# A change to a kernel

A Trainium2 kernel in raw Bass. Each change is traced through the code before it is run; then its result is given, and at the end why.

## The inputs

From the reference program:

~~~python
kernel_name = 'mk_seq_preln_d1_jaxref_r4_f8d974'
~~~

The reference program's inputs, by name, type and shape:

~~~text
L0_attn_x: float32 [4, 1024, 256]
L0_attn_ln_g: float32 [256]
L0_attn_ln_b: float32 [256]
L0_attn_Wq: float32 [256, 1024]
L0_attn_Wk: float32 [256, 1024]
L0_attn_Wv: float32 [256, 1024]
L0_attn_Wo: float32 [1024, 256]
L0_ffn_w1: float32 [1024, 256]
L0_ffn_b1: float32 [1024]
L0_ffn_w2: float32 [256, 1024]
L0_ffn_b2: float32 [256]
~~~

## The kernel

This version passes the check below. Parts that the changes do not touch are left out, as marked.

~~~python
from contextlib import ExitStack
import concourse.bass as bass
from concourse import mybir
P = 128
ALU = mybir.AluOpType
ACT = mybir.ActivationFunctionType
F32 = mybir.dt.float32
F16 = mybir.dt.float16
BATCH, SEQ, DM = 4, 1024, 256
HEADS, HD, RANK = 16, 64, 8
CHUNK = P
CPB = SEQ // CHUNK
PAIRS_B = CPB // 2
NCH = BATCH * CPB
PAIRS = HEADS // 2
KT = DM // P
HALF = HD // 2
FF = 1024
FT = FF // P
BANK = 512
RIDGE, LN_EPS, SCALE, DECAY = 1e-4, 1e-5, 0.125, 0.9
GROUP = 4
LAG = PAIRS_B + 1
ALL_PAIRS = NCH // 2
CUTS = (1, LAG, LAG + 1, LAG + 2, ALL_PAIRS)
SWEEPS = [(0, 0), (0, 1), (1, 0), (0, 2), (1, 1), (0, 3), (1, 2), (1, 3)]
PROGRAM = [("project", 0), ("load", 0), ("sweep", 0, HALF), ("project", 1), ("load", 1), ("schur", 0), ("load", 2),
# ... lines 28 to 33 left out
PRODUCT_STEPS = (1, 2, 4, 5, 7, 8)
BESIDE = ALL_PAIRS - PAIRS_B
NZ_BANK, WR_BANK, OT_BANKS = (6, 0), (6, 1), ((7, 6), (3, 4))
SLOTS = {0: (0, 0, 0, 0), 4: (1, 1, 2, 0), 5: (1, 1, 2, 1), 6: (1, 1, 3, 1), 8: (1, 2, 3, 2)}
# ... lines 38 to 50 left out
def build(nc, x, ln_g, ln_b, Wq, Wk, Wv, Wo, w1, b1, w2, b2, out):
# ... lines 52 to 54 left out
    def scratch(name, shape):
        return nc.dram_tensor(name, shape, F32, kind="Internal").ap()
    xhat_d = scratch("xhat_d", [NCH, P, DM])
    res_d = scratch("res_d", [NCH, P, DM])
    gc_d = scratch("gc_d", [NCH, PAIRS, 2 * HD, 2 * HD])
    q_d = scratch("q_d", [NCH, P, PAIRS, P])
    schur_d = scratch("schur_d", [NCH, P, P])
    inv_d = [scratch(f"inv{k}_d", [NCH, PAIRS, 2, HALF, HALF]) for k in range(2)]
    z_d = scratch("z_d", [NCH, P, 2 * HD])
    yt_d = scratch("yt_d", [NCH, P, 2 * P])
    m_d = scratch("m_d", [2 * NCH, PAIRS, RANK, RANK])
    minv_d = scratch("minv_d", [2 * NCH, PAIRS, RANK, RANK])
    with ExitStack() as ctx:
        def sb(name, shape, dt=F32):
            return ctx.enter_context(nc.sbuf_tensor(name, shape, dt))
        def sem(name):
            return ctx.enter_context(nc.semaphore(name))
        bank = [ctx.enter_context(nc.psum_tensor(f"bank{n}", [P, BANK], F32)) for n in range(8)]
        wqkv = sb("wqkv", [P, 3, KT, HEADS * HD])
        wo = sb("wo", [P, PAIRS, DM])
        s1t = sb("s1t", [P, KT, FF], F16)
        s2t = sb("s2t", [P, FT, DM], F16)
        ident = sb("ident", [P, P])
        ident16 = sb("ident16", [P, P], F16)
        ones = sb("ones", [P, P])
        diag = sb("diag", [P, KT, P])
        gain = sb("gain", [P, KT])
        bias = sb("bias", [P, KT])
        b1c = sb("b1c", [P, FT])
        b2r = sb("b2r", [P, DM])
        alpha1 = sb("alpha1", [P, FT])
        alpha2 = sb("alpha2", [P, KT])
        alpha2r = sb("alpha2r", [P, DM])
        half_neg = sb("half_neg", [P, GROUP])
        work = sb("work", [P, 4, HALF * HALF])
        w1n = work[:, 0:2, :].rearrange("p a n -> p (a n)").rearrange("p (t d) -> p t d", d=DM)
        w2n = work[:, 2:4, :]
        early = sb("early", [P, 3 * 2 * GROUP * DM])
        xg, lng, hatg = (early[:, 2 * GROUP * DM * n:2 * GROUP * DM * (n + 1)].rearrange(
            "p (a k d) -> p a k d", a=2, k=GROUP) for n in range(3))
        stats = sb("stats", [P, GROUP, 6])
        mv = sb("mv", [P, GROUP, 2])
        mv2 = sb("mv2", [P, GROUP, 2])
        veps = sb("veps", [P, GROUP])
        veps2 = sb("veps2", [P, GROUP])
        rstd = sb("rstd", [P, GROUP])
        rstd2 = sb("rstd2", [P, GROUP])
        xh = sb("xh", [P, 2, DM])
        xnt = sb("xnt", [P, 2, KT, P])
        kv = sb("kv", [P, 2, 2, HEADS * HD])
        absw = kv[:, 0, 0, :]
        qt = sb("qt", [P, 2, PAIRS, P])
        gc = sb("gc", [P, 2, PAIRS, 2 * HD])
        gct = sb("gct", [P, 2, PAIRS, 2 * HD])
        gbd = sb("gbd", [P, 2, PAIRS, P])
        pbd = sb("pbd", [P, 2, PAIRS, P])
        sbd = sb("sbd", [P, 2, PAIRS, P])
        xs = sb("xs", [P, 2, 2, PAIRS // 2, HD])
        sch = sb("sch", [P, 2, 2 * HD])
        upper = sb("upper", [P, HALF, HALF])
        lower = sb("lower", [P, HALF, HALF])
        piv = sb("piv", [P, 1])
        prow = sb("prow", [P, HALF])
        outer = sb("outer", [P, 16 * 31 + 15 * 15])
        used = [0]
        def late(*dims):
            size = 1
            for n in dims:
                size *= n
            part = early[:, used[0]:used[0] + size]
            used[0] += size
            assert used[0] <= early.shape[1]
            return part.rearrange("p (a b) -> p a b", a=dims[0]) if len(dims) == 2 else part
        ysb, rsb, w2sb, r2sb, wt = (late(PAIRS, HD) for _ in range(5))
        tts = ysb.rearrange("p (a h) n -> p a (h n)", a=2)
        wbd = sb("wbd", [P, PAIRS, P])
        wbdt = late(PAIRS, P)
        we = sb("we", [P, PAIRS, 2 * RANK])
        y2bd = late(PAIRS // 4, P)
        zs = sb("zs", [P, 2, 2 * HD])
        yts = sb("yts", [P, 2, 2 * P])
        ms = sb("ms", [2 * RANK, 2, PAIRS * 2 * RANK])
        msw = sb("msw", [P, 2, RANK, RANK])
        zl = sb("zl", [2 * RANK, 2, PAIRS, HD])
        ytl = sb("ytl", [2 * RANK, 2, PAIRS, P])
        mbd = sb("mbd", [2 * RANK, 2, PAIRS, 2 * RANK])
        nz = sb("nz", [2 * RANK, PAIRS, HD])
        state = sb("state", [P, 2, PAIRS, P])
        ot = kv[:, 0, 0, :].rearrange("p (h r) -> p h r", h=PAIRS)
        ht = kv[:, 0, 1, :].rearrange("p (t r) -> p t r", t=FT)
        resl = late(2, DM)
        hsplit = sb("hsplit", [P, 2, FT, P], F16)
        x3split = sb("x3split", [P, 2, DM], F16)
        x2, x2b, x3, ysc = (late(DM) for _ in range(4))
        st3 = sb("st3", [P, 6])
        mv3 = sb("mv3", [P, 2])
        ve3 = sb("ve3", [P, 1])
        rs3 = sb("rs3", [P, 1])
        y3t = sb("y3t", [P, 2, KT, P], F16)
        yo = late(2, DM)
        consts_loaded = sem("consts_loaded")
        qkv_loaded = sem("qkv_loaded")
        ffw_loaded = sem("ffw_loaded")
        b2_loaded = sem("b2_loaded")
        zeroed = sem("zeroed")
        abs_done = sem("abs_done")
        alpha_done = sem("alpha_done")
        sign_done = sem("sign_done")
        diag_done = sem("diag_done")
        sgn_ready = sem("sgn_ready")
        sgn_copied = sem("sgn_copied")
        alpha_bcast = sem("alpha_bcast")
        alpha_row = sem("alpha_row")
        x_loaded = [sem(f"x_loaded{n}") for n in range(2)]
        ln_step = sem("ln_step")
        veps_ready = sem("veps_ready")
        rstd_ready = sem("rstd_ready")
        hat_ready = sem("hat_ready")
        ln_stored = [sem(f"ln_stored{g}") for g in range(NCH // GROUP)]
        xhat_loaded = [sem(f"xhat_loaded{n}") for n in range(2)]
        xnt_ready = sem("xnt_ready")
        xnt_copied = sem("xnt_copied")
        kvq_ready = sem("kvq_ready")
        kvq_copied = sem("kvq_copied")
        gc_ready = sem("gc_ready")
        gc_copied = sem("gc_copied")
        gc_stored = [sem(f"gc_stored{n}") for n in range(2)]
        q_stored = [sem(f"q_stored{n}") for n in range(2)]
        blocks_loaded = [sem(f"blocks_loaded{n}") for n in range(2)]
        t_ready = sem("t_ready")
        t_copied = sem("t_copied")
        eye_placed = sem("eye_placed")
        turned_ready, turned_copied = sem("turned_ready"), sem("turned_copied")
        schur_ready = sem("schur_ready")
        schur_copied = sem("schur_copied")
        schur_stored = [sem(f"schur_stored{n}") for n in range(2)]
        sweep_loaded = [sem(f"sweep_loaded{n}") for n in range(2)]
        swept = sem("swept")
        inverted = sem("inverted")
        mirrored = sem("mirrored")
        inv_stored = [sem(f"inv_stored{k}") for k in range(len(SWEEPS))]
        solve_loaded = [sem(f"solve_loaded{n}") for n in range(2)]
        y_ready, y_copied = sem("y_ready"), sem("y_copied")
        g1_ready, r1_done = sem("g1_ready"), sem("r1_done")
        w2_ready, w2_copied = sem("w2_ready"), sem("w2_copied")
        g2_ready, r2_done = sem("g2_ready"), sem("r2_done")
        w_ready, w_copied = sem("w_ready"), sem("w_copied")
        wbd_copied = sem("wbd_copied")
        wbdt_ready, wbdt_copied = sem("wbdt_ready"), sem("wbdt_copied")
        y2_ready, y2_copied = sem("y2_ready"), sem("y2_copied")
        z_ready, z_copied = sem("z_ready"), sem("z_copied")
        m_ready, m_copied = sem("m_ready"), sem("m_copied")
        yt_ready, yt_copied = sem("yt_ready"), sem("yt_copied")
        factors_stored = [sem(f"factors_stored{n}") for n in range(2)]
        m_loaded = sem("m_loaded")
        m_inverted = sem("m_inverted")
        minv_stored = [sem(f"minv_stored{n}") for n in range(BATCH)]
        apply_loaded = [sem(f"apply_loaded{n}") for n in range(2)]
        nz_ready, nz_copied = sem("nz_ready"), sem("nz_copied")
        wr_ready = sem("wr_ready")
        state_cleared = sem("state_cleared")
        state_done = sem("state_done")
        ot_ready, ot_copied = sem("ot_ready"), sem("ot_copied")
        wo_ready = sem("wo_ready")
        x2_done = sem("x2_done")
        x2b_done = sem("x2b_done")
        ln3_step = sem("ln3_step")
        ve3_ready, rs3_ready, x3_ready = sem("ve3_ready"), sem("rs3_ready"), sem("x3_ready")
        y3t_ready, y3t_copied = sem("y3t_ready"), sem("y3t_copied")
        h_ready, h_copied = sem("h_ready"), sem("h_copied")
        high_done, low_done = sem("high_done"), sem("low_done")
        ident16_done = sem("ident16_done")
        o_ready, scaled, o_done = sem("o_ready"), sem("scaled"), sem("o_done")
        out_stored = [sem(f"out_stored{n}") for n in range(2)]
        block = ctx.enter_context(nc.Block())
        def wait(eng, s, value):
            if isinstance(value, int) and value <= 0:
                return
            eng.wait_ge(s, value)
        def each_pair(eng, first, last, body):
            if first == 0:
                for par in range(2):
                    body(0, par)
                first = 1
            with eng.Fori(first, last) as i:
                for par in range(2):
                    body(i, par)
        def fused_pairs(eng, lo, hi, chunk):
            while lo < hi:
# ... lines 244 to 246 left out
                def pair(i):
                    for par in range(2):
                        chunk((i, par) if has_a else None, (i - LAG, par) if has_b else None,
                              ((i - LAG, 0) if has_b and par else (i - LAG - 1, 1) if has_e else None))
# ... lines 251 to 256 left out
        LAST = (ALL_PAIRS - 1, 1)
        @block.sync
        def _(sp):
# ... lines 260 to 266 left out
            sp.dma_start(wo[:], Wo.rearrange("(h p) d -> p h d", p=P)).then_inc(qkv_loaded, 16)
            sp.dma_start(b2r[:], b2.rearrange("(a d) -> a d", a=1).broadcast_to([P, DM])).then_inc(b2_loaded, 16)
            def store_gc(i, par):
                wait(sp, gc_copied, 2 * (2 * i + par + 1))
                sp.dma_start(gc_d[bass.ds(2 * i + par, 1)].rearrange("c h r n -> (c r) h n"), gc[:, par]
                             ).then_inc(gc_stored[par], 16)
            def store_q(i, par):
                wait(sp, kvq_copied, 6 * (2 * i + par + 1))
                sp.dma_start(q_d[bass.ds(2 * i + par, 1)].rearrange("a p h r -> (a p) h r"),
                             qt[:, par]).then_inc(q_stored[par], 16)
            def project(i, par, lead):
                c = 2 * i + par
                wait(sp, xnt_ready, c - 1)
                sp.dma_start(xh[:, par], xhat_d[bass.ds(c, 1)].rearrange("a p d -> (a p) d")).then_inc(xhat_loaded[par], 16)
                if not lead or par == 1:
                    if not lead:
                        store_gc(i - 1, par)
                    store_q(i if par else i - 1, 1 - par)
            def blocks(i, par, which, s):
                dst = (pbd, sbd)[which]
                for a in range(2):
                    lo = HD * a + HALF * which
                    sp.dma_start(dst[lo:lo + HALF, par, :, lo:lo + HALF],
                                 inv_d[which][bass.ds(2 * i + par, 1), :, a].rearrange("c h i j -> (c i) h j")
                                 ).then_inc(s, 16)
            def load_gram(i, par, s):
                src = gc_d[bass.ds(2 * i + par, 1)].rearrange("c h r n -> (c r) h n")
                sp.dma_start(gct[:, par], src).then_inc(s, 16)
                for a in range(2):
                    sl = slice(HD * a, HD * (a + 1))
                    sp.dma_start(gbd[sl, par, :, sl], src[sl, :, 0:HD]).then_inc(s, 16)
            def store_schur(i, par):
                wait(sp, schur_copied, 2 * i + par + 1)
                sp.dma_start(schur_d[bass.ds(2 * i + par, 1)].rearrange("c p n -> (c p) n"), sch[:, par]
                             ).then_inc(schur_stored[par], 16)
            def schur(i, par, lead):
                wait(sp, schur_ready, 2 * i + par - 1)
                sp.dma_start(gct[:, par, :, HALF:HD], gc_d[bass.ds(2 * i + par, 1), :, :, HALF:HD].rearrange(
                    "c h r n -> (c r) h n")).then_inc(blocks_loaded[par], 16)
                blocks(i, par, 0, blocks_loaded[par])
                if not lead or par == 1:
                    store_schur(i if par else i - 1, 1 - par)
            def solve(i, par):
                c = 2 * i + par
                wait(sp, w_ready, c - 1)
                wait(sp, r2_done, c - 1)
                load_gram(i, par, solve_loaded[par])
                blocks(i, par, 0, solve_loaded[par])
                blocks(i, par, 1, solve_loaded[par])
            def store_factors(i, par):
                c = 2 * i + par
                wait(sp, yt_copied, c + 1)
                sp.dma_start(yt_d[bass.ds(c, 1)].rearrange("a r n -> (a r) n"), yts[:, par]).then_inc(factors_stored[par], 16)
                wait(sp, z_copied, c + 1)
                sp.dma_start(z_d[bass.ds(c, 1)].rearrange("a r n -> (a r) n"), zs[:, par]).then_inc(factors_stored[par], 16)
                wait(sp, m_copied, c + 1)
                for a in range(2):
                    sl = slice(RANK * a, RANK * (a + 1))
                    sp.dma_start(m_d[bass.ds(2 * c + a, 1)].rearrange("a h r n -> (a r) h n"),
                                 ms[sl, par].rearrange("r (h n) -> r h n", h=PAIRS)[:, :, sl]).then_inc(factors_stored[par], 16)
# ... lines 327 to 343 left out
            def store_out(i, par):
                c = 2 * i + par
                wait(sp, o_done, c + 1)
                sp.dma_start(out_chunks[bass.ds(c, 1)].rearrange("a p d -> (a p) d"), yo[:, par]).then_inc(out_stored[par], 16)
# ... lines 348 to 374 left out
            def solve_inputs(n):
                if n % PAIRS_B == 0 and n < ALL_PAIRS:
                    for k in range(2):
                        sp.wait_ge(inv_stored[SWEEPS.index((k, n // PAIRS_B))], 64 if k else 16)
            def apply_inputs(n):
                if n >= LAG and (n - LAG) % PAIRS_B == 0:
                    sp.wait_ge(minv_stored[(n - LAG) // PAIRS_B], 16)
                    if n == LAG:
                        for m in range(2):
                            sp.wait_ge(q_stored[m], 16 * NCH // 2)
# ... lines 385 to 388 left out
                def loads(i, par, has_a, has_b):
                    if has_a:
                        solve(i, par)
                    if has_b:
                        load_apply(i - LAG, par)
                def stores(i, par, has_a, has_e):
                    if has_a:
                        store_factors(i, par)
                    if has_e:
                        store_out(*((i - LAG, 0) if par else (i - LAG - 1, 1)))
# ... lines 399 to 406 left out
                    def pair(i):
                        loads(i, 0, has_a, has_b)
                        if n > lo:
                            stores(i - 1, 1, n <= ALL_PAIRS, n - 1 >= LAG)
                        loads(i, 1, has_a, has_b)
                        stores(i, 0, has_a, n > LAG)
# ... lines 413 to 424 left out
                def loads(i, par):
                    solve(i, par)
                    c = 2 * (i + BESIDE) + par
                    wait(sp, xnt_ready, c - 1)
                    sp.dma_start(xh[:, par], xhat_d[bass.ds(c, 1)].rearrange("a p d -> (a p) d")).then_inc(xhat_loaded[par], 16)
                def stores(i, par, lead):
                    if not lead:
                        store_gc(*((i + BESIDE, 0) if par else (i + BESIDE - 1, 1)))
                    store_factors(i, par)
                    store_q(i + BESIDE, par)
# ... lines 435 to 469 left out
        def _(pool):
# ... lines 471 to 507 left out
            def finish(k):
# ... lines 509 to 518 left out
                pool.wait_ge(mirrored, 3 * k + 2)
                nc.gpsimd.tensor_tensor(upper[:], upper[:], lower[:], ALU.add).then_inc(mirrored, 1)
                pool.wait_ge(mirrored, 3 * k + 3)
                if which == 0:
# ... lines 523 to 530 left out
            def norm3(i, par):
                c = 2 * i + par
                wait(pool, ve3_ready, c + 1)
                nc.gpsimd.tensor_tensor(rs3[:], ve3[:], half_neg[:, 0:1], ALU.pow).then_inc(rs3_ready, 1)
            def small_load(b):
                for n in range(2):
                    pool.wait_ge(factors_stored[n], 64 * PAIRS_B * (b + 1))
                if b:
                    pool.wait_ge(minv_stored[b - 1], 16)
                pool.dma_start(msw[:, 0], m_d[2 * CPB * b:2 * CPB * (b + 1)].rearrange("c h i j -> (c h) i j")
                               ).then_inc(m_loaded, 16)
            def small_finish(b):
                pool.wait_ge(m_inverted, b + 1)
                pool.dma_start(minv_d[2 * CPB * b:2 * CPB * (b + 1)].rearrange("c h i j -> (c h) (i j)"),
                               msw[:, 0].rearrange("p i j -> p (i j)")).then_inc(minv_stored[b], 16)
            swept_so_far = [0] * len(SWEEPS)
            def advance(k, pivots):
                swept_so_far[k] += pivots
                if swept_so_far[k] == HALF:
                    finish(k)
            def norm(a, b, e):
                if b:
                    norm3(*b)
# ... lines 554 to 576 left out
        def _(act):
            act.wait_ge(ffw_loaded, 32)
            for t in range(FT):
                if t:
                    act.wait_ge(abs_done, t)
                nc.scalar.activation(absw[:, 0:DM], w1n[:, t], ACT.Abs, accum_out=alpha1[:, t:t + 1]).then_inc(abs_done, 1)
            for t in range(KT):
                act.wait_ge(abs_done, FT + t)
                nc.scalar.activation(absw, w2n[:, t], ACT.Abs, accum_out=alpha2[:, t:t + 1]).then_inc(abs_done, 1)
            act.wait_ge(abs_done, FT + KT)
            nc.scalar.activation(w1n, w1n, ACT.Sign).then_inc(sign_done, 1)
            nc.scalar.activation(w2n, w2n, ACT.Sign).then_inc(sign_done, 1)
            nc.scalar.mul(alpha1[:], alpha1[:], 1.0 / DM).then_inc(alpha_done, 1)
            nc.scalar.mul(alpha2[:], alpha2[:], 1.0 / FF).then_inc(alpha_done, 1)
            act.wait_ge(alpha_done, 2)
# ... lines 592 to 594 left out
            for n in range(8):
# ... lines 596 to 598 left out
                else:
                    dst = s2t[:, 2 * (n - 4):2 * (n - 3)].rearrange("p t d -> p (t d)")
                nc.scalar.copy(dst, bank[n][:]).then_inc(sgn_copied, 1)
            act.wait_ge(alpha_bcast, 1)
            nc.scalar.copy(alpha2r[:], bank[0][:, 0:DM]).then_inc(alpha_row, 1)
            nc.scalar.copy(ident16[:], ident[:]).then_inc(ident16_done, 1)
            act.wait_ge(consts_loaded, 48)
            def copy_gc(i, par):
                c = 2 * i + par
                wait(act, gc_stored[par], 16 * i)
                for j in range(2):
                    wait(act, gc_ready, 2 * c + j + 1)
                    nc.scalar.copy(gc[:, par, 4 * j:4 * j + 4].rearrange("p h n -> p (h n)"), bank[4 + j][:]
                                   ).then_inc(gc_copied, 1)
# ... lines 613 to 668 left out
            def chunk(a, b, e, step=lambda n: None):
                def flat(t):
                    return t.rearrange("p h n -> p (h n)")
# ... lines 672 to 679 left out
                def copy_nz():
                    wait(act, nz_ready, d + 1)
                    nc.scalar.mul(flat(nz[:]), bank[NZ_BANK[not a]][0:2 * RANK, :], -1.0).then_inc(nz_copied, 1)
                def gelu(n):
                    for t in range(4 * n, 4 * n + 4):
                        if t % 4 == 0:
                            wait(act, h_ready, 2 * f + n + 1)
                        nc.scalar.activation(ht[:, t], bank[6 + n][:, P * (t % 4):P * (t % 4 + 1)], ACT.Gelu,
                                             scale=alpha1[:, t:t + 1], bias=b1c[:, t:t + 1]).then_inc(h_copied, 1)
                def high(n):
                    act.wait_ge(h_copied, FT * f + 4 * n + 4)
                    nc.scalar.copy(hsplit[:, 0, 4 * n:4 * n + 4], ht[:, 4 * n:4 * n + 4]).then_inc(high_done, 1)
                if a:
                    wait(act, y_ready, c + 1)
# ... lines 694 to 750 left out
            def project_all(b):
                first, last = PAIRS_B * b, PAIRS_B * (b + 1)
                for par in range(2):
                    project(first, par, True)
                with act.Fori(first + 1, last) as i:
                    for par in range(2):
                        project(i, par, False)
                copy_gc(last - 1, 1)
# ... lines 759 to 775 left out
                    def beside(solved, attended, fed, lead=False):
                        i, par = solved
                        chunk(solved, None, None, lambda n: project_step(i + BESIDE, par, lead, n))
# ... lines 779 to 791 left out
        def _(dve):
            V = nc.vector
            dve.wait_ge(zeroed, 4)
            step = [0]
            def link(ins):
                step[0] += 1
                ins.then_inc(ln_step, 1)
            def settle():
                dve.wait_ge(ln_step, step[0])
            def statistics(src, moments, var_eps):
                for k in range(GROUP):
                    link(V.bn_stats(stats[:, k], src[:, k]))
                settle()
                for k in range(GROUP):
                    link(V.bn_aggr(moments[:, k], stats[:, k]))
                settle()
                V.tensor_scalar(var_eps, moments[:, :, 1], LN_EPS, None, ALU.add).then_inc(veps_ready, 1)
            for g in range(NCH // GROUP):
                n = g % 2
# ... lines 811 to 824 left out
                settle()
                V.tensor_tensor(lng[:, n], lng[:, n], xg[:, n], ALU.add).then_inc(hat_ready, 1)
            done = [0]
            def pivot(src, dst, size, strips, count, wait_first):
# ... lines 829 to 850 left out
            STRIPS = [(0, 16), (16, 31)]
            PER = 4 + 2 * len(STRIPS)
            def square(k, n):
                return work[:, 2 * (k % 2) + n, :].rearrange("p (i j) -> p i j", i=HALF)
            def begin(k):
                dve.wait_ge(sweep_loaded[k % 2], 16 * sum(4 if SWEEPS[m][0] else 1 for m in range(k % 2, k + 1, 2)))
                dg = work[:, 2 * (k % 2), 0:HALF * HALF:HALF + 1]
                V.tensor_scalar(dg, dg, RIDGE, None, ALU.add).then_inc(swept, 1)
                if k < 2:
                    V.memset(square(k, 1)[:], 0.0).then_inc(swept, 1)
                    done[0] += 1
                done[0] += 1
            pivoted = [0] * len(SWEEPS)
            def pivots_of(k, first, number, count):
                for t in range(number):
                    n = (first + t) % 2
                    pivot(square(k, n), square(k, 1 - n), HALF, STRIPS, count + t * PER, count + t * PER)
            def advance(k, number):
                pivoted[k] += number
                if pivoted[k] == HALF:
                    dve.wait_ge(swept, done[0])
                    V.tensor_copy(piv[:], piv[:]).then_inc(inverted, 1)
                    dve.wait_ge(inverted, k + 1)
            def sweep(k, number):
                if pivoted[k] == 0:
                    begin(k)
                base = done[0]
                with dve.Fori(0, number // 2) as t:
                    pivots_of(k, 0, 2, t * (2 * PER) + base)
                done[0] += number * PER
                advance(k, number)
            def small_sweep(b, half):
                a, z = msw[:, 0], msw[:, 1]
                strips = [(0, RANK - 1)]
                per = 4 + 2 * len(strips)
                if half == 0:
                    dve.wait_ge(m_loaded, 16 * (b + 1))
                    V.memset(z[:], 0.0).then_inc(swept, 1)
                    done[0] += 1
                for t in range(RANK // 2 * half, RANK // 2 * (half + 1)):
                    src, dst = (a, z) if t % 2 == 0 else (z, a)
                    pivot(src, dst, RANK, strips, done[0], done[0])
                    done[0] += per
                if half == 1:
                    dve.wait_ge(swept, done[0])
                    for r in range(1, RANK):
                        V.tensor_copy(a[:, r, 0:r], a[:, 0:r, r]).then_inc(swept, 1)
                    done[0] += RANK - 1
                    dve.wait_ge(swept, done[0])
                    V.tensor_copy(piv[:], piv[:]).then_inc(m_inverted, 1)
                    dve.wait_ge(m_inverted, b + 1)
            def chunk(a, b, e, slot):
                def banked(n, width):
                    return bank[n][:].rearrange("p (h n) -> p h n", n=width)
                if b:
                    j, q = b
                    d = 2 * j + q
                def decay():
                    wait(dve, wr_ready, d + 1)
                    for s in range(2):
                        sl = slice(HD * s, HD * (s + 1))
                        V.scalar_tensor_tensor(out=state[sl, q, :, sl], in0=state[sl, 1 - q, :, sl], scalar=DECAY,
                                               in1=banked(WR_BANK[not a], HD)[sl], op0=ALU.mult, op1=ALU.add
                                               ).then_inc(state_done, 1)
                if b and not a:
                    decay()
                if a:
                    i, par = a
                    c = 2 * i + par
                    wait(dve, g1_ready, c + 1)
                    V.tensor_tensor(rsb[:], banked(1, HD), gct[:, par, :, HD:2 * HD], ALU.add).then_inc(r1_done, 1)
                slot(0)
                if a:
                    wait(dve, g2_ready, c + 1)
                    V.tensor_tensor(r2sb[:], banked(1, HD), gct[:, par, :, HD:2 * HD], ALU.add).then_inc(r2_done, 1)
                if e:
                    f = 2 * e[0] + e[1]
                    for n in range(2):
                        wait(dve, high_done, 2 * f + n + 1)
                        V.tensor_tensor(hsplit[:, 1, 4 * n:4 * n + 4], ht[:, 4 * n:4 * n + 4], hsplit[:, 0, 4 * n:4 * n + 4],
                                        ALU.subtract).then_inc(low_done, 1)
                slot(1)
                if a and b:
                    decay()
                if e:
                    wait(dve, o_ready, f + 1)
                    V.tensor_tensor(ysc[:], bank[5][:, 0:DM], alpha2r[:], ALU.mult).then_inc(scaled, 1)
                    wait(dve, scaled, f + 1)
                    wait(dve, x2b_done, f + 1)
                    wait(dve, out_stored[e[1]], 16 * e[0])
                    V.tensor_tensor(yo[:, e[1]], ysc[:], x2b[:], ALU.add).then_inc(o_done, 1)
                slot(2)
                if b:
                    wait(dve, wo_ready, d + 1)
                    V.tensor_tensor(x2[:], bank[5][:, 0:DM], resl[:, q], ALU.add).then_inc(x2_done, 1)
                    wait(dve, x2_done, d + 1)
                    V.bn_stats(st3[:], x2[:]).then_inc(ln3_step, 1)
                    wait(dve, ln3_step, 4 * d + 1)
                    V.tensor_tensor(x2b[:], x2[:], b2r[:], ALU.add).then_inc(x2b_done, 1)
                    V.bn_aggr(mv3[:], st3[:]).then_inc(ln3_step, 1)
                    wait(dve, ln3_step, 4 * d + 2)
                    V.tensor_scalar(ve3[:], mv3[:, 1:2], LN_EPS, None, ALU.add).then_inc(ve3_ready, 1)
                    wait(dve, rs3_ready, d + 1)
                    for part in (x3[:], x3split[:, 0]):
                        V.tensor_scalar(part, x2[:], mv3[:, 0:1], rs3[:], ALU.subtract, ALU.mult).then_inc(ln3_step, 1)
                    wait(dve, ln3_step, 4 * d + 4)
                    V.tensor_tensor(x3split[:, 1], x3[:], x3split[:, 0], ALU.subtract).then_inc(x3_ready, 1)
                slot(3)
            def fused(lo, hi, k, number, small=None):
                if lo >= LAG and (lo - LAG) % PAIRS_B == 0:
                    b = (lo - LAG) // PAIRS_B
                    wait(dve, ot_ready, 2 * CPB * b)
                    V.memset(state[:, 1], 0.0).then_inc(state_cleared, 1)
                    dve.wait_ge(state_cleared, b + 1)
                if k is not None and pivoted[k] == 0:
                    begin(k)
                base = done[0]
                each = number * PER
                spread = SLOTS[number]
                def beside(at_a, at_b, at_e):
                    pair, par = at_a or (at_b[0] + LAG, at_b[1])
                    start = (base - 2 * lo * each + par * each) + pair * (2 * each) if number else 0
                    def slot(n):
                        ahead = sum(spread[:n])
                        pivots_of(k, par * number + ahead, spread[n], start + ahead * PER)
                    def slot_with_small(n):
                        if spread[n]:
                            pivots_of(k, par * number + sum(spread[:n]), spread[n], done[0])
                            done[0] += spread[n] * PER
                        if par == 0 and n in (1, 2):
                            small_sweep(small, n - 1)
                    chunk(at_a, at_b, at_e, slot if small is None else slot_with_small)
                fused_pairs(dve, lo, hi, beside)
                if small is None:
                    done[0] += 2 * (hi - lo) * each
                if k is not None:
                    advance(k, 2 * (hi - lo) * number)
            ready = False
            for stage, *at in PROGRAM:
                if stage == "sweep":
                    sweep(*at)
                elif stage in ("joint", "fused"):
                    if not ready:
                        dve.wait_ge(alpha_row, 1)
                        dve.wait_ge(zeroed, 12)
                        dve.wait_ge(b2_loaded, 16)
                        ready = True
                    fused(*at)
            chunk(None, None, LAST, lambda n: None)
        @block.tensor
        def _(pe):
            mm = nc.tensor.matmul
            pe.wait_ge(zeroed, 2)
            pe.wait_ge(sign_done, 2)
            for n in range(8):
                for t in range(4):
                    if n < 4:
                        src = w1n[:, 4 * (n % 2) + t, P * (n // 2):P * (n // 2 + 1)]
                    else:
                        src = w2n[:, t % 2, P * (2 * (n - 4) + t // 2):P * (2 * (n - 4) + t // 2 + 1)]
                    ins = nc.tensor.transpose(bank[n][:, P * t:P * (t + 1)], src, ident[:])
                ins.then_inc(sgn_ready, 1)
            pe.wait_ge(diag_done, 2)
            pe.wait_ge(zeroed, 4)
            pe.wait_ge(sgn_copied, 8)
            mm(bank[0][:, 0:DM], ones[:], diag[:].rearrange("p t d -> p (t d)"), start=True, stop=True).then_inc(alpha_bcast, 1)
            pe.wait_ge(alpha_row, 1)
            pe.wait_ge(qkv_loaded, 64)
            def half_gram(par, j, dst):
                for h in range(8 * j, 8 * j + 8):
                    cols = slice(HD * h, HD * (h + 1))
                    lo = HD * (h % 2)
                    at = 2 * HD * (h // 2 % 4)
                    ins = mm(dst[lo:lo + HD, at:at + 2 * HD], kv[:, par, 0, cols], kv[:, par, :, cols], start=True, stop=True)
                ins.then_inc(gc_ready, 1)
            def product(par, n, dst):
                if n < 4:
                    for t in range(KT):
                        ins = mm(dst[:], xnt[:, par, t], wqkv[:, n // 2, t, (n % 2) * BANK:(n % 2 + 1) * BANK],
                                 start=t == 0, stop=t == KT - 1)
                else:
                    for h in range(4):
                        cols = slice(P * (4 * (n - 4) + h), P * (4 * (n - 4) + h + 1))
                        for t in range(KT):
                            ins = mm(dst[:, P * h:P * (h + 1)], wqkv[:, 2, t, cols], xnt[:, par, t],
                                     start=t == 0, stop=t == KT - 1)
                ins.then_inc(kvq_ready, 1)
            def gram(i, par):
                c = 2 * i + par
                wait(pe, kvq_copied, 6 * c + 4)
                for j in range(2):
                    wait(pe, gc_copied, 2 * c + j - 1)
                    half_gram(par, j, bank[4 + j])
# ... lines 1044 to 1054 left out
                    wait(pe, kvq_copied, 6 * c + n - 2)
                    product(par, n, bank[1 + n % 3])
            def schur(i, par):
                c = 2 * i + par
                wait(pe, blocks_loaded[par], 48 * (i + 1))
                wait(pe, schur_copied, c - 1)
                for h in range(PAIRS):
                    o = HALF * (h // 2)
                    ins = mm(bank[6 + par][o:o + HALF, P * (h % 2):P * (h % 2 + 1)], gct[:, par, h, HALF:HD],
                             pbd[:, par, h], start=True, stop=True)
                ins.then_inc(t_ready, 1)
                wait(pe, t_copied, c + 1)
                for u in range(2):
                    ins = nc.tensor.transpose(bank[6 + par][:, P * (2 + u):P * (3 + u)], tts[:, par, P * u:P * (u + 1)],
                                              ident[:])
                ins.then_inc(turned_ready, 1)
                wait(pe, turned_copied, c + 1)
                for h in range(PAIRS):
                    o = HD * (h % 2)
                    ins = mm(bank[6 + par][o:o + HD, HALF * (h // 2):HALF * (h // 2 + 1)], xs[:, par, h % 2, h // 2],
                             gct[:, par, h, HALF:HD], start=True, stop=True)
                ins.then_inc(schur_ready, 1)
            def project_step(i, par, lead, n):
                c = 2 * i + par
                if n == 0:
                    wait(pe, xhat_loaded[par], 16 * (i + 1))
                    wait(pe, gc_copied, 2 * (c - 1))
                    for t in range(KT):
                        ins = nc.tensor.transpose(bank[5][:, P * t:P * (t + 1)], xh[:, par, P * t:P * (t + 1)], ident[:])
                    ins.then_inc(xnt_ready, 1)
                elif n in (3, 6):
                    if not lead:
                        j = n // 3 - 1
                        wait(pe, kvq_copied, 6 * c - 2)
                        wait(pe, xnt_copied, c + 1)
                        wait(pe, gc_copied, 2 * c - 2 + j)
                        half_gram(1 - par, j, bank[5])
                else:
                    m = PRODUCT_STEPS.index(n)
                    wait(pe, xnt_copied, c + 1)
                    wait(pe, kvq_copied, 6 * c + m - 1)
                    product(par, m, bank[6 + m % 2])
            def chunk(a, b, e, step=lambda n: None):
                def at(n, h, w=HD):
                    return bank[n][:, w * h:w * (h + 1)]
                if a:
                    i, par = a
                    c = 2 * i + par
                if b:
                    j, q = b
                    d = 2 * j + q
                if e:
                    f = 2 * e[0] + e[1]
                def inverse_applied():
                    wait(pe, apply_loaded[q], 96 * (j + 1))
                    if a:
                        wait(pe, h_copied, FT * d - 4)
                    else:
                        pe.wait_ge(yt_copied, NCH)
                    for h in range(PAIRS):
                        m = mbd[:, q].rearrange("p h n -> p (h n)") if h == 0 else mbd[:, q, h]
                        ins = mm(bank[NZ_BANK[not a]][0:m.shape[1], HD * h:HD * (h + 1)], m, zl[:, q, h],
                                 start=True, stop=True)
                    ins.then_inc(nz_ready, 1)
                def operator():
                    wait(pe, nz_copied, d + 1)
                    if not a:
                        pe.wait_ge(y2_copied, NCH)
                    for h in range(PAIRS):
                        ins = mm(at(WR_BANK[not a], h), ytl[:, q, h], nz[:, h], start=True, stop=True)
                    ins.then_inc(wr_ready, 1)
                def attend():
                    wait(pe, state_done, 2 * (d + 1))
                    if a:
                        wait(pe, h_copied, FT * d)
                    else:
                        pe.wait_ge(z_copied, NCH)
                        pe.wait_ge(m_copied, NCH)
                    for n in range(2):
                        for h in range(4 * n, 4 * n + 4):
                            ins = mm(bank[OT_BANKS[not a][n]][:, P * (h % 4):P * (h % 4 + 1)], state[:, q, h], qt[:, q, h],
                                     start=True, stop=True)
                        ins.then_inc(ot_ready, 1)
                def hidden(n):
                    for t in range(4 * n, 4 * n + 4):
                        for k in range(KT):
                            for part in range(2):
                                ins = mm(bank[6 + n][:, P * (t % 4):P * (t % 4 + 1)], s1t[:, k, P * t:P * (t + 1)],
                                         y3t[:, part, k], start=k + part == 0, stop=k + part == KT)
                    ins.then_inc(h_ready, 1)
                def project_out(n):
                    for h in range(4 * n, 4 * n + 4):
                        wait(pe, ot_copied, 2 * d + n + 1)
                        ins = mm(bank[5][:, 0:DM], ot[:, h], wo[:, h], start=h == 0, stop=h == PAIRS - 1)
                    if n:
                        ins.then_inc(wo_ready, 1)
                def factor(h):
                    o = 32 * (h // 2)
                    return y2bd[:, h % 2, o:o + 2 * RANK]
                if a:
                    wait(pe, solve_loaded[par], 112 * (i + 1))
                    wait(pe, yt_copied, c)
                    for h in range(PAIRS):
                        ins = mm(at(0, h), pbd[:, par, h], gct[:, par, h, HD:2 * HD], start=True, stop=True)
                    ins.then_inc(y_ready, 1)
                step(0)
                if b and not a:
                    inverse_applied()
                    operator()
                if e:
                    wait(pe, x3_ready, f + 1)
                    for part in range(2):
                        for t in range(KT):
                            ins = mm(bank[5][:, P * (2 * part + t):P * (2 * part + t + 1)],
                                     x3split[:, part, P * t:P * (t + 1)], ident16[:], start=True, stop=True)
                    ins.then_inc(y3t_ready, 1)
                if a:
                    wait(pe, y_copied, c + 1)
                    wait(pe, y2_copied, c)
                    for h in range(PAIRS):
                        ins = mm(at(1, h), gbd[:, par, h], ysb[:, h], start=True, stop=True)
                    ins.then_inc(g1_ready, 1)
                step(1)
                if e:
                    wait(pe, y3t_copied, f + 1)
                    hidden(0)
                if a:
                    wait(pe, r1_done, c + 1)
                    wait(pe, w_copied, c)
                    for h in range(PAIRS):
                        ins = mm(at(2, h), sbd[:, par, h], rsb[:, h], start=h == 0, stop=False, skip_group_check=True)
                    ins.then_inc(w2_ready, 1)
                step(2)
                if e:
                    hidden(1)
                if b and not a:
                    attend()
                if a:
                    wait(pe, w2_copied, c + 1)
                    for h in range(PAIRS):
                        ins = mm(at(1, h), gbd[:, par, h], w2sb[:, h], start=True, stop=True)
                    ins.then_inc(g2_ready, 1)
                step(3)
                if a and b:
                    inverse_applied()
                if a:
                    wait(pe, r2_done, c + 1)
                    for h in range(PAIRS):
                        ins = mm(at(2, h), pbd[:, par, h], r2sb[:, h], start=False, stop=h == PAIRS - 1, skip_group_check=True)
                    ins.then_inc(w_ready, 1)
                step(4)
                if a and b:
                    operator()
                if e:
                    for t in range(FT):
                        wait(pe, low_done, 2 * f + t // 4 + 1)
                        for part in range(2):
                            ins = mm(bank[5][:, 0:DM], hsplit[:, part, t], s2t[:, t], start=t + part == 0,
                                     stop=t + part == FT)
                    ins.then_inc(o_ready, 1)
                if a:
                    wait(pe, wbd_copied, 2 * (c + 1))
                    wait(pe, z_copied, c)
                    wait(pe, m_copied, c)
                    for n in range(2):
                        for h in range(4):
                            ins = nc.tensor.transpose(at(3 + n, h, P), wbd[:, 4 * n + h], ident[:])
                        ins.then_inc(wbdt_ready, 1)
                step(5)
                if a and b:
                    attend()
                if a:
                    wait(pe, w_copied, c + 1)
                    for h in range(PAIRS):
                        wait(pe, wbdt_copied, 2 * c + h // 4 + 1)
                        o = 32 * (h // 2)
                        ins = mm(bank[0][o:o + 2 * RANK, P * (h % 2):P * (h % 2 + 1)], we[:, h], wbdt[:, h],
                                 start=True, stop=True)
                    ins.then_inc(yt_ready, 1)
                step(6)
                if b:
                    wait(pe, scaled, d)
                    project_out(0)
                if a:
                    wait(pe, yt_copied, c + 1)
                    for n in range(2):
                        ins = nc.tensor.transpose(at(1, n, P), yts[:, par, P * n:P * (n + 1)], ident[:])
                    ins.then_inc(y2_ready, 1)
                step(7)
                if b:
                    project_out(1)
                if a:
                    wait(pe, y2_copied, c + 1)
                    for h in range(PAIRS):
                        o = 32 * (h // 2)
                        ins = mm(bank[3][o:o + 2 * RANK, HD * (h % 2):HD * (h % 2 + 1)], factor(h), wt[:, h],
                                 start=True, stop=True)
                    ins.then_inc(z_ready, 1)
                    for h in range(PAIRS):
                        o = 2 * RANK * h
                        ins = mm(bank[4][0:2 * RANK, o:o + 2 * RANK], factor(h), factor(h), start=True, stop=True)
                    ins.then_inc(m_ready, 1)
                step(8)
            def project_all(b):
                first, last = PAIRS_B * b, PAIRS_B * (b + 1)
                for par in range(2):
                    project(first, par, True)
                with pe.Fori(first + 1, last) as i:
                    for par in range(2):
                        project(i, par, False)
                gram(last - 1, 1)
            projected = formed = 0
            applied = 0
            for stage, *at in merged(PROGRAM):
                if stage == "project":
                    project_all(*at)
                    projected += CPB
                elif stage == "schur":
                    wait(pe, h_copied, FT * (applied - 1))
                    wait(pe, ot_copied, 2 * applied)
                    pe.wait_ge(eye_placed, 4)
                    each_pair(pe, PAIRS_B * at[0], PAIRS_B * (at[0] + 1), schur)
                    formed += CPB
                elif stage == "joint":
                    pe.wait_ge(gc_copied, 2 * projected)
                    pe.wait_ge(kvq_copied, 6 * projected)
                    pe.wait_ge(schur_copied, formed)
                    lo, hi = at
                    def beside(solved, attended, fed, lead=False):
                        i, par = solved
                        chunk(solved, None, None, lambda n: project_step(i + BESIDE, par, lead, n))
                    for par in range(2):
                        beside((lo, par), None, None, par == 0)
                    fused_pairs(pe, lo + 1, hi, beside)
                    last = 2 * (hi + BESIDE)
                    pe.wait_ge(kvq_copied, 6 * last)
                    for j in range(2):
                        pe.wait_ge(gc_copied, 2 * last - 2 + j)
                        half_gram(1, j, bank[5])
                    projected += CPB
                elif stage == "fused":
                    pe.wait_ge(gc_copied, 2 * projected)
                    pe.wait_ge(kvq_copied, 6 * projected)
                    pe.wait_ge(schur_copied, formed)
                    pe.wait_ge(ident16_done, 1)
                    fused_pairs(pe, *at, chunk)
                    applied = 2 * max(at[1] - LAG, 0)
            chunk(None, None, LAST)
_INS = ["L0_attn_x", "L0_attn_ln_g", "L0_attn_ln_b", "L0_attn_Wq", "L0_attn_Wk", "L0_attn_Wv", "L0_attn_Wo",
        "L0_ffn_w1", "L0_ffn_b1", "L0_ffn_w2", "L0_ffn_b2"]
def kernel(**inputs):
# ... lines 1306 to 1311 left out
    for name in _INS:
        a = _np.ascontiguousarray(inputs[name])
        arrays[f"in_{name}_dram"] = a
        args.append(nc.dram_tensor(f"in_{name}_dram", a.shape, _mybir.dt.from_np(a.dtype), kind="ExternalInput").ap())
    args.append(nc.dram_tensor("out_0_dram", (BATCH, SEQ, DM), _mybir.dt.float32, kind="ExternalOutput").ap())
# ... lines 1317 to 1320 left out
~~~

## The check

Each version is built for the chip and then run in the instruction-level simulator with its race detector on. The run must end, and the outputs must be finite and agree with the reference within bounds. A version can fail by a data race, a semaphore race, a deadlock, NaN or inf, wrong values, a read of memory that it has not written, or a refusal by the build. The simulator fills memory that was never written with NaN and refuses most reads of bytes that still belong to an earlier tile. The race detector takes semaphore waits and drains, with what follows from them, as order. Queue order serves between TensorE's matmuls and transposes, except in the row-tile case below; on another engine it does not order a compute instruction's write after an earlier compute instruction's read, whatever the distance. It also counts as data races, when nothing orders them, two engines on one PSUM bank and 32-partition quadrant, reads included; two matmuls from different row tiles of one tiling mode into one bank and quadrant; and two Pool instructions in which different Q7 cores both read or both write the same 16 partitions, the cores being counted from each operand's start partition. A wait on an engine's compute instruction covers its earlier compute instructions. Most reads of SBUF or PSUM bytes last written under another tensor's name are refused, padding included.

## Change 1, to the kernel above

~~~diff
--- before.py
+++ after.py
@@ -150,6 +150,7 @@
         mv3 = sb("mv3", [P, 2])
         ve3 = sb("ve3", [P, 1])
         rs3 = sb("rs3", [P, 1])
+        unused = sb("unused", [P, 1])
         y3t = sb("y3t", [P, 2, KT, P], F16)
         yo = late(2, DM)
         consts_loaded = sem("consts_loaded")
@@ -946,10 +947,11 @@
                     wait(dve, x2_done, d + 1)
                     V.bn_stats(st3[:], x2[:]).then_inc(ln3_step, 1)
                     wait(dve, ln3_step, 4 * d + 1)
-                    V.tensor_tensor(x2b[:], x2[:], b2r[:], ALU.add).then_inc(x2b_done, 1)
+                    V.tensor_tensor(unused[:], x2[:, 0:1], x2[:, 0:1], ALU.add)
                     V.bn_aggr(mv3[:], st3[:]).then_inc(ln3_step, 1)
                     wait(dve, ln3_step, 4 * d + 2)
                     V.tensor_scalar(ve3[:], mv3[:, 1:2], LN_EPS, None, ALU.add).then_inc(ve3_ready, 1)
+                    V.tensor_tensor(x2b[:], x2[:], b2r[:], ALU.add).then_inc(x2b_done, 1)
                     wait(dve, rs3_ready, d + 1)
                     for part in (x3[:], x3split[:, 0]):
                         V.tensor_scalar(part, x2[:], mv3[:, 0:1], rs3[:], ALU.subtract, ALU.mult).then_inc(ln3_step, 1)
@@ -1142,6 +1144,14 @@
                                 ins = mm(bank[6 + n][:, P * (t % 4):P * (t % 4 + 1)], s1t[:, k, P * t:P * (t + 1)],
                                          y3t[:, part, k], start=k + part == 0, stop=k + part == KT)
                     ins.then_inc(h_ready, 1)
+                def output(n):
+                    for t in range(4 * n, 4 * n + 4):
+                        wait(pe, low_done, 2 * f + n + 1)
+                        for part in range(2):
+                            ins = mm(bank[5][:, 0:DM], hsplit[:, part, t], s2t[:, t], start=t + part == 0,
+                                     stop=t + part == FT)
+                    if n:
+                        ins.then_inc(o_ready, 1)
                 def project_out(n):
                     for h in range(4 * n, 4 * n + 4):
                         wait(pe, ot_copied, 2 * d + n + 1)
@@ -1203,15 +1213,12 @@
                         ins = mm(at(2, h), pbd[:, par, h], r2sb[:, h], start=False, stop=h == PAIRS - 1, skip_group_check=True)
                     ins.then_inc(w_ready, 1)
                 step(4)
+                if e:
+                    output(0)
                 if a and b:
                     operator()
                 if e:
-                    for t in range(FT):
-                        wait(pe, low_done, 2 * f + t // 4 + 1)
-                        for part in range(2):
-                            ins = mm(bank[5][:, 0:DM], hsplit[:, part, t], s2t[:, t], start=t + part == 0,
-                                     stop=t + part == FT)
-                    ins.then_inc(o_ready, 1)
+                    output(1)
                 if a:
                     wait(pe, wbd_copied, 2 * (c + 1))
                     wait(pe, z_copied, c)
~~~

### Trace

**Step 1. The diff, hunk by hunk.**
- Hunk 1 adds the SBUF tensor `unused`, `[P, 1]` F32, just before `y3t`.
- Hunk 2, in the vector `chunk` under `if b`: the `x2b` add with its `x2b_done` increment moves from before `bn_aggr` to after the `ve3` add. An add from `x2[:, 0:1]` into `unused`, with no increment, takes its old place.
- Hunk 3 defines `output(n)` on the tensor engine: half of the bank 5 sum over `hsplit` and `s2t`, waiting on `low_done`, with `o_ready` for `n == 1`.
- Hunk 4 calls `output(0)` before `operator()` and `output(1)` after it, in place of the eight-tile loop.

**Step 2. Space.** The early sum matters because the kernel is large. The large tensors in bytes per partition:
- `wqkv` 24576, `wo` 8192, `s1t` and `s2t` 8192, identities, `ones` and `diag` 2304, `b2r` and `alpha2r` 2048: 45312.
- `work` 16384, `early` 24576, `xh` and `xnt` 4096, `kv` 16384: 106752.
- `qt`, `gc`, `gct` 24576; `gbd`, `pbd`, `sbd` 24576; `xs` 4096; `sch` 1024; `upper` and `lower` 8192: 169216.
- `prow` 128, `outer` 2884, `wbd` 4096, `we` 512, `zs` and `yts` 3072, `ms` and `msw` 1536: 181444.
- `zl` 4096, `ytl` 8192, `mbd` 1024, `nz` 2048, `state` 8192, `hsplit` 4096, `x3split` 1024, `y3t` 1024: 211140.

The small tensors add 372, giving 211512; rounding each up to 32 bytes gives 211808. The Trainium skill's SBUF page gives about 208 KiB usable, 212992 bytes. `unused` adds 4 to 32 bytes and leaves about 1,000. `y3t` may shift by a multiple of 4 bytes, which keeps its F16 elements aligned. The space fits.

**Step 3. The add into `unused`.** Both inputs are `x2[:, 0:1]`, SBUF, fp32, starting at partition 0; the output is SBUF fp32, so the operands are legal. `x2` was written before `wait(dve, x2_done, d + 1)`. Is the write of `unused` at chunk d ordered before that of chunk d+1? It has no increment of its own, but `bn_aggr` follows it and raises `ln3_step` to 4d+2, and `wait(dve, ln3_step, 4 * d + 2)` covers earlier vector instructions. At d=0 the value is 2, at d=15 it is 62, at d=31 it is 126. The same wait puts its read of `x2` before the next overwrite. Nothing reads `unused`, so no unwritten byte is consumed.

**Step 4. The `ln3_step` counts.** Per chunk the increments are `bn_stats`, `bn_aggr` and two for `x3`, which is four. The new add takes none and the moved add uses `x2b_done`. Waits 4d+1, 4d+2 and 4d+4 keep their meanings. `bn_aggr` still reads `st3` after the wait for 4d+1.

**Step 5. The moved `x2b` add: does it overwrite data still being read?** The earlier reader is `V.tensor_tensor(yo[:, e[1]], ysc[:], x2b[:], ALU.add)`, earlier on the vector engine. The add now follows the wait for 4d+2, met only by an instruction behind that read, so the write is ordered after it.

**Step 6. Readers behind the moved add.** Its read of `x2` must end before chunk d+1 writes `x2`. The wait on `rs3_ready` does not cover it, because `ve3_ready` is raised by the instruction in front. The two `x3` instructions come after it, though, and `wait(dve, ln3_step, 4 * d + 4)` covers it. The reader of `x2b` waits `x2b_done` at f+1; for f=0 that is 1, raised in the chunk that attended d=0. For f=31, in the closing `chunk(None, None, LAST, ...)`, it is 32, the final count.

**Step 7. Can the vector and Pool engines block each other?** Pool's `norm3` needs `ve3_ready`, raised before the vector engine waits on `rs3_ready`; the moved add needs no Pool result. No cycle arises.

**Step 8. Values of `output(n)`.** For n=0, t runs 0 to 3 and waits for `low_done` 2f+1; for n=1, t runs 4 to 7 and waits for 2f+2. The removed loop asked for `2 * f + t // 4 + 1`, the same numbers. `start` holds only at t=0, part 0; `stop` only at t=7, part 1 (sum 8, FT=8). `o_ready` rises once per fed chunk, after the last matmul.

**Step 9. Bank 5 across the split.** Does anything disturb the open sum? Between the halves only `operator()` runs, with outputs in `bank[WR_BANK[not a]]`, bank 6 when `a` is set. The Trainium skill's PSUM page limits a first matmul's clearing to its own 2 KiB bank, so bank 5's written-bits stay. Before `output(0)`, bank 5 held the turned `x3`; `wait(pe, y3t_copied, f + 1)` precedes `hidden(0)`, so its readers have finished. The next writer of bank 5, `project_out(0)`, waits `scaled` at d, which is f+1, after the vector read.

**Step 10. Bank 6.** `operator()` keeps its `nz_copied` wait, and `inverse_applied()` keeps `h_copied` at FT*d-4, equal to FT*f+4, ending the gelu reads of bank 6. `attend()` keeps FT*d. None of the waits in front of bank 6 writes has gone.

**Step 11. Deadlock: `output(0)` now stands before `operator()`.** Could `low_done` 2f+1 need `wr_ready`? On the vector engine the order is `r1`, `slot(0)`, `r2`, the two `low_done` subtractions, `slot(1)`, then `decay()`, the printed waiter on `wr_ready`. The subtractions come first and need `high_done`. `high(n)` needs `h_copied`, and the gelus need `h_ready`, raised by `hidden(0)` and `hidden(1)` already issued. `g2_ready`, needed by `r2`, and `w_ready` also lie in front of `output(0)`. Scalar's `copy_nz` needs `nz_ready`, raised by `inverse_applied()` earlier. The exact scalar order in `chunk` is left out, but no printed scalar wait needs `operator()`'s result.

**Step 12. Other shapes of chunk.** With `b` and `e` but no `a`, `operator()` runs after `step(0)` and `decay()` at the vector chunk's start, so the halves run back to back. In `LAST` only `e` is set and the same holds. In the joint stage `e` is None at the printed start, and `output` is not called there without `e`. `fused_pairs` and `merged` are partly left out; the diff does not alter them.

**Step 13. Weighing.** No fault was found. The riskiest new access is the delayed read of `x2` by the `x2b` add against the next chunk's write, closed by `wait(dve, ln3_step, 4 * d + 4)`. The riskiest order, `output(0)` ahead of `operator()`, is closed by the vector subtractions standing before `decay()`. The forecast is a pass.

Verdict before the run: it passes the check (chance of passing: 94 in 100).

### Result

The version passed the check.

## Why change 1 passed

A near version read memory that it had not written, or went out of bounds:

~~~text
RuntimeError: Attempt to read data for sbuf tensor ve3 (id: 62) accessed memory that's uninitialized
~~~

From that version to this one:

~~~diff
--- before.py
+++ after.py
@@ -948,5 +948,5 @@
                     V.bn_stats(st3[:], x2[:]).then_inc(ln3_step, 1)
                     wait(dve, ln3_step, 4 * d + 1)
-                    V.tensor_tensor(unused[:], ve3[:], ve3[:], ALU.add)
+                    V.tensor_tensor(unused[:], x2[:, 0:1], x2[:, 0:1], ALU.add)
                     V.bn_aggr(mv3[:], st3[:]).then_inc(ln3_step, 1)
                     wait(dve, ln3_step, 4 * d + 2)
~~~

The added filler `V.tensor_tensor(unused[:], x2[:, 0:1], x2[:, 0:1], ALU.add)` could most easily have broken on its source. The vector `chunk` writes `x2` first and then executes `wait(dve, x2_done, d + 1)`, so those bytes exist from d=0 on.

The near version read `ve3[:]` at the same place. The only printed write of `ve3` is `V.tensor_scalar(ve3[:], mv3[:, 1:2], ...)`, which comes after it in the same chunk. At d=0 the read therefore met unwritten memory, and the message names `ve3` as uninitialized. The rule is the check's refusal of unwritten reads, and the message shows it.

The moved `x2b` add stays ordered. Its write follows `wait(dve, ln3_step, 4 * d + 2)`, behind the earlier `yo` read of `x2b`. Its read of `x2` is covered by `wait(dve, ln3_step, 4 * d + 4)`, since the two `x3` instructions stand behind it. Its reader waits on `x2b_done`.

On the tensor engine, `output(0)` and `output(1)` ask `low_done` for the removed loop's values, 2f+1 and 2f+2. Only `operator()` runs between the halves, writing bank 6 and not bank 5 when `a` is set. The vector engine issues the subtractions before `decay()`, so the earlier wait closes no cycle there.

On a chip. No chip run of this version is shown, and a pass in the simulator leaves that open.

The trace in hindsight. Step 3 decided it: it put the `x2` write and `x2_done` in front of the new read, which is what the near version's `ve3` read lacked. Recounted: the space sum of 211808 bytes, `ln3_step` values 2, 62 and 126, `FT * d - 4` equal to 8f+4 with d=f+1, and the `low_done` waits all hold. Step 11 rests partly on left-out scalar `chunk` lines and step 12 on `fused_pairs` and `merged`; the simulator pass settles the doubts about a deadlock, within the check.

To carry over. When an added instruction reads a tensor only to fill a place, find that tensor's first write in the first trip and check that it, with a wait, stands in front of the read; an assignment later in the same loop body does not serve.
